# PSUM bank layout and semaphore waits of the linear-attention query phase, with evacuation of each half moved earlier and a rotating mixT buffer

A Trainium2 kernel in raw Bass, reviewed for correctness before it was run.

## The reference

~~~python
import numpy as np
import jax
import jax.numpy as jnp
def _softmax(x, axis=-1):
    return jax.nn.softmax(x, axis=axis)
def _gelu(x):
    return jax.nn.gelu(x, approximate=True)
def _silu(x):
    return jax.nn.silu(x)
def _sigmoid(x):
    return jax.nn.sigmoid(x)
def _layernorm(x, axis=-1, eps=1e-05):
    m = jnp.mean(x, axis=axis, keepdims=True)
    v = jnp.var(x, axis=axis, keepdims=True)
    return (x - m) / jnp.sqrt(v + eps)
def _scatter_add(tgt, idx, src, axis=0):
    return tgt.at[idx].add(src)
def _segment_sum(src, seg, n):
    return jax.ops.segment_sum(src, seg, n)
kernel_name = 'mk_gps_d1_gnn_r16_641b1f'
def setup_inputs(seed: int=0):
    np.random.seed(seed)
    _w = jnp.asarray
    def _rec_inputs():
        import jax
        import jax.numpy as jnp
        _gk = jax.random.key(seed)
        x = -0.0006008 + 1.001 * jax.random.normal(jax.random.fold_in(_gk, 1), (3125, 256), jnp.float32)
        src = jax.random.randint(jax.random.fold_in(_gk, 2), (50000,), 0, 3125, jnp.int32)
        dst = jnp.minimum((3125 * jax.random.uniform(jax.random.fold_in(_gk, 3), (50000,)) ** 2.0).astype(jnp.int32), 49999)
        _o = jnp.argsort(dst, stable=True)
        src = src[_o]
        dst = dst[_o]
        return (x, src, dst)
    x, src, dst = _rec_inputs()
    def _L0_gnn_setup():
        import jax, jax.numpy as jnp
        import numpy as np
        N, E, D = (625, 20000, 256)
        key = jax.random.key(seed)
        k1, k2, k3, k4 = jax.random.split(key, 4)
        x = jax.random.normal(k1, (N, D), dtype=jnp.float32)
        edge_index = jax.random.randint(k2, (2, E), 0, N, dtype=jnp.int64)
        s = 1.0 / np.sqrt(D)
        w1 = jax.random.uniform(k3, (D, D), dtype=jnp.float32, minval=-s, maxval=s)
        b1 = jnp.zeros((D,), dtype=jnp.float32)
        w2 = jax.random.uniform(k4, (D, D), dtype=jnp.float32, minval=-s, maxval=s)
        b2 = jnp.zeros((D,), dtype=jnp.float32)
        return {'x': x, 'edge_index': edge_index, 'w1': w1, 'b1': b1, 'w2': w2, 'b2': b2}
    _L0_gnn_all = _L0_gnn_setup()
    _L0_gnn_in = {k: v for k, v in _L0_gnn_all.items() if k in ('w1', 'b1', 'w2', 'b2')}
    del _L0_gnn_all
    def _L0_mix_setup():
        import jax, jax.numpy as jnp
        import numpy as np
        A, Bc, Cc = (0.5, 1.0, 1.0)
        H = 8
        EPS = 1e-12
        def _normalize(t):
            n = jnp.linalg.norm(t, axis=-1, keepdims=True)
            return t / jnp.maximum(n, EPS)
        key = jax.random.key(seed)
        ks = jax.random.split(key, 5)
        B, N, C = (8, 128, 256)
        D = C // H
        x = jax.random.normal(ks[0], (B, N, C), dtype=jnp.float32)
        Wqkv = jax.random.normal(ks[1], (3 * H * D, C), dtype=jnp.float32) * 0.02
        bqkv = jnp.zeros((3 * H * D,), dtype=jnp.float32)
        Wproj = jax.random.normal(ks[2], (C, H * D), dtype=jnp.float32) * 0.02
        bproj = jnp.zeros((C,), dtype=jnp.float32)
        temperature = jnp.ones((1, H, 1, 1), dtype=jnp.float32)
        return {'x': x, 'Wqkv': Wqkv, 'bqkv': bqkv, 'Wproj': Wproj, 'bproj': bproj, 'temperature': temperature}
    _L0_mix_all = _L0_mix_setup()
    _L0_mix_in = {k: v for k, v in _L0_mix_all.items() if k in ('Wqkv', 'bqkv', 'Wproj', 'bproj', 'temperature')}
    del _L0_mix_all
    def _L0_ffn_setup():
        import jax, jax.numpy as jnp
        import numpy as np
        B, S, H, F, E, K = (8, 256, 256, 512, 16, 2)
        EPS = 1e-05
        key = jax.random.key(seed)
        ks = jax.random.split(key, 9)
        sc = 0.02
        return {'x': jax.random.normal(ks[0], (B, S, H), dtype=jnp.float32), 'gate_w': jax.random.normal(ks[1], (H, E), dtype=jnp.float32) * sc, 'gate_b': jnp.zeros((E,), dtype=jnp.float32), 'w1': jax.random.normal(ks[2], (E, H, F), dtype=jnp.float32) * sc, 'b1': jnp.zeros((E, F), dtype=jnp.float32), 'w2': jax.random.normal(ks[3], (E, F, H), dtype=jnp.float32) * sc, 'b2': jnp.zeros((E, H), dtype=jnp.float32), 'gamma': jnp.ones((H,), dtype=jnp.float32), 'beta': jnp.zeros((H,), dtype=jnp.float32)}
    _L0_ffn_all = _L0_ffn_setup()
    _L0_ffn_in = {k: v for k, v in _L0_ffn_all.items() if k in ('gate_w', 'gate_b', 'w1', 'b1', 'w2', 'b2', 'gamma', 'beta')}
    del _L0_ffn_all
    return {'x': x, 'src': src, 'dst': dst, 'L0_gnn_w1': _L0_gnn_in['w1'], 'L0_gnn_b1': _L0_gnn_in['b1'], 'L0_gnn_w2': _L0_gnn_in['w2'], 'L0_gnn_b2': _L0_gnn_in['b2'], 'L0_mix_Wqkv': _L0_mix_in['Wqkv'], 'L0_mix_bqkv': _L0_mix_in['bqkv'], 'L0_mix_Wproj': _L0_mix_in['Wproj'], 'L0_mix_bproj': _L0_mix_in['bproj'], 'L0_mix_temperature': _L0_mix_in['temperature'], 'L0_ffn_gate_w': _L0_ffn_in['gate_w'], 'L0_ffn_gate_b': _L0_ffn_in['gate_b'], 'L0_ffn_w1': _L0_ffn_in['w1'], 'L0_ffn_b1': _L0_ffn_in['b1'], 'L0_ffn_w2': _L0_ffn_in['w2'], 'L0_ffn_b2': _L0_ffn_in['b2'], 'L0_ffn_gamma': _L0_ffn_in['gamma'], 'L0_ffn_beta': _L0_ffn_in['beta']}
def reference(x, src, dst, L0_gnn_w1, L0_gnn_b1, L0_gnn_w2, L0_gnn_b2, L0_mix_Wqkv, L0_mix_bqkv, L0_mix_Wproj, L0_mix_bproj, L0_mix_temperature, L0_ffn_gate_w, L0_ffn_gate_b, L0_ffn_w1, L0_ffn_b1, L0_ffn_w2, L0_ffn_b2, L0_ffn_gamma, L0_ffn_beta):
    import jax
    import jax.numpy as jnp
    def _L0_gnn_ref(x, edge_index, w1, b1, w2, b2):
        import jax, jax.numpy as jnp
        import numpy as np
        N, E, D = (625, 20000, 256)
        def mlp(h):
            return jax.nn.relu(h @ w1 + b1) @ w2 + b2
        row, col = (edge_index[0], edge_index[1])
        msgs = mlp(x[col])
        agg = jax.ops.segment_sum(msgs, row, num_segments=x.shape[0])
        return mlp(x + agg)
    def _L0_mix_ref(x, Wqkv, bqkv, Wproj, bproj, temperature):
        import jax, jax.numpy as jnp
        import numpy as np
        A, Bc, Cc = (0.5, 1.0, 1.0)
        H = 8
        EPS = 1e-12
        def _normalize(t):
            n = jnp.linalg.norm(t, axis=-1, keepdims=True)
            return t / jnp.maximum(n, EPS)
        B, N, C = x.shape
        D = C // H
        scale = float(D) ** 0.25
        qkv = (x @ Wqkv.T + bqkv).reshape(B, N, 3, H, D)
        qkv = jnp.transpose(qkv, (2, 0, 3, 1, 4))
        q, k, v = (qkv[0], qkv[1], qkv[2])
        q = q * scale
        v1 = jnp.concatenate([jnp.ones((B, H, N, 1), dtype=v.dtype), v], axis=-1)
        qn = _normalize(q) * (scale * temperature)
        kn = _normalize(k) * scale
        vN = v1 / N
        kv_mod = jnp.einsum('bhni,bhnj,bhne->bhije', kn, kn, vN)
        kv = jnp.einsum('bhnd,bhne->bhde', kn, vN)
        vsum = jnp.sum(vN, axis=-2)[:, :, None, :]
        y = A * jnp.einsum('bhni,bhnj,bhije->bhne', qn, qn, kv_mod) + scale ** 2 * Bc * jnp.einsum('bhnd,bhde->bhne', qn, kv) + scale ** 4 * Cc * vsum
        y_norm, y = (y[..., :1], y[..., 1:])
        y = y / y_norm
        out = jnp.transpose(y, (0, 2, 1, 3)).reshape(B, N, H * D)
        return out @ Wproj.T + bproj
    def _L0_ffn_ref(x, gate_w, gate_b, w1, b1, w2, b2, gamma, beta):
        import jax, jax.numpy as jnp
        import numpy as np
        B, S, H, F, E, K = (8, 256, 256, 512, 16, 2)
        EPS = 1e-05
        gate_logits = x @ gate_w + gate_b
        topk_vals, topk_idx = jax.lax.top_k(gate_logits, K)
        topk_w = jax.nn.softmax(topk_vals, axis=-1)
        h = jax.nn.relu(jnp.einsum('bsh,ehf->bsef', x, w1) + b1)
        expert_out = jnp.einsum('bsef,efh->bseh', h, w2) + b2
        sel = jnp.take_along_axis(expert_out, topk_idx[:, :, :, None], axis=2)
        moe = jnp.sum(topk_w[..., None] * sel, axis=2)
        y = x + moe
        mu = jnp.mean(y, axis=-1, keepdims=True)
        var = jnp.var(y, axis=-1, keepdims=True)
        return (y - mu) / jnp.sqrt(var + EPS) * gamma + beta
    edge_index = jnp.stack([src, dst])
    xn = _layernorm(x, axis=-1)
    x = x + _L0_gnn_ref(xn, edge_index, L0_gnn_w1, L0_gnn_b1, L0_gnn_w2, L0_gnn_b2) + _L0_mix_ref(xn[None], L0_mix_Wqkv, L0_mix_bqkv, L0_mix_Wproj, L0_mix_bproj, L0_mix_temperature)[0]
    x = x + _L0_ffn_ref(_layernorm(x, axis=-1)[None], L0_ffn_gate_w, L0_ffn_gate_b, L0_ffn_w1, L0_ffn_b1, L0_ffn_w2, L0_ffn_b2, L0_ffn_gamma, L0_ffn_beta)[0]
    return x
_drawn_inputs = setup_inputs
def setup_inputs(seed=0):
    import zlib
    import numpy as np
    out = dict(_drawn_inputs(seed))
    spreads = {'L0_gnn_b1': (0.0, 0.1),
     'L0_gnn_b2': (0.0, 0.1),
     'L0_mix_bqkv': (0.0, 0.313),
     'L0_mix_bproj': (0.0, 0.1),
     'L0_mix_temperature': (1.0, 0.6),
     'L0_ffn_gate_b': (0.0, 0.282),
     'L0_ffn_b1': (0.0, 0.772),
     'L0_ffn_b2': (0.0, 0.1),
     'L0_ffn_gamma': (1.0, 0.2),
     'L0_ffn_beta': (0.0, 0.1)}
    factors = {'L0_mix_Wqkv': 24.644}
    for name, (base, spread) in spreads.items():
        noise = np.random.default_rng([zlib.crc32(name.encode()), seed]).standard_normal(out[name].shape)
        drawn = base * np.exp(spread * noise) if base else spread * noise
        out[name] = jnp.asarray(drawn.astype(out[name].dtype))
    for name, factor in factors.items():
        out[name] = (out[name] * factor).astype(out[name].dtype)
    return out
~~~

## The kernel before

This version failed with a data race:

~~~text
PsumBankConflict: PSUM bank conflict (core 0): Activation READ(banks1) and the earlier PE WRITE(banks1) both use PSUM bank 2, partitions 0-31, and nothing orders them: the earlier instruction is PE instruction #1192 and engine Activation is only synchronized with PE instructions through #1189. Two engines may not access one 2048-byte PSUM bank within the same 32-partition quadrant at the same time, reads included and whether or not their bytes overlap (here partitions 0-127 on PE and 0-127 on Activation): the bank is one single-ported RAM per partition and the hardware does not arbitrate. On trn2 the NEFF runs to completion and NRT reports TRAINIUM_NC_ERROR_TYPE_PSUM_COLLISION (NRT_EXEC_COMPLETED_WITH_ERR, code 1004), a colliding read can return corrupted data and a colliding Activation or DVE write is mostly dropped; measured for every pairing of a PE write, an Activation read or write and a DVE read or write in one block, clean across quadrants and across banks. Order the two with a semaphore wait, or put them on different banks. (neuron-cc's scheduler fences such pairs, in a pass concourse does not run; Tile serializes the accesses to each PSUM bank.)
Prior Instruction I-12012 :  PE Matmult out=[dt.float32@banks1_set+250:[[1024, 128], [1, 250]]] in=[dt.float32@big_set+21521:[[32768, 32], [1, 250]], dt.float32@mid_set+1152:[[4352, 32], [1, 128]]] start_tensor_calc=True stop_tensor_calc=True tile_size=(32, 128) tile_position=(0, 0) 
[cut]
~~~

Parts that the change does not touch are left out, as marked.

~~~python
import numpy as np
import concourse.bass as bass
from concourse import mybir
from contextlib import ExitStack
F32 = mybir.dt.float32
F16 = mybir.dt.float16
BF16 = mybir.dt.bfloat16
I32 = mybir.dt.int32
I16 = mybir.dt.int16
U32 = mybir.dt.uint32
ALU = mybir.AluOpType
ACT = mybir.ActivationFunctionType
AX = mybir.AxisListType
N, D, E = 3125, 256, 50000
P, T = 125, 25
G = 5
EC = E // P
SLOT = 128
EARLY = 160
PER = 10
RING = 10
FRONT_ACT = (2, 5, 8, 11, 14)
COUNT_TILES = (2, 3, 4)
KEY_ACT = (1, 3, 5, 7, 9)
NB = T
NQ = 416
GB = 8
SETS = 3
NBATCH = NQ // GB
H, DH = 8, 32
CH = 2 * P
CHUNKS = T // 2 + 1
HALVES = 2 * CHUNKS
NX, FF = 16, 512
NT = 64
BEHIND = [[], [], [0, 1], [2, 3], [4]]
VECTOR_ADDS = (3, 4)
MAGIC = 12582912.0
MID = 1562
SCALE2 = float(DH) ** 0.5
LN_EPS = 1e-5
# ... lines 42 to 58 left out
class Chain:
# ... lines 60 to 64 left out
    def wait(self):
        self.eng.wait_ge(self.sem, self.base + self.n)
    def enter(self, i, first, per):
        self.start, self.per = self.base + self.n, per
        self.base, self.n = self.start + (i - first) * per, 0
# ... lines 70 to 193 left out
def program(nc, x, src, dst, gnn_w1, gnn_b1, gnn_w2, gnn_b2, Wqkv, bqkv, Wproj, bproj, temperature,
            gate_w, gate_b, ffn_w1, ffn_b1, ffn_w2, ffn_b2, gamma, beta, out):
    ctx = ExitStack()
    with ctx:
        def sb(name, words):
            return ctx.enter_context(nc.sbuf_tensor(name, [128, words], F32))
        def sem(name):
            return ctx.enter_context(nc.semaphore(name))
# ... lines 202 to 271 left out
        m = Region(mid, 4 * D, 10 * D)
        sel_f = m.take([4, 128])
        selT = m.take([4, 128])
        a_neg = m.take([2, 128])
# ... lines 276 to 349 left out
        b = Region(big, phase, sort_end)
        msgs = [big[:, 3 * D * k + D:3 * D * k + 2 * D] for k in range(SETS * GB)]
        hot_src = big[:, 0:SETS * GB * 3 * D].rearrange("p (a k c) -> p a k c", a=SETS, k=GB)[:, :, :, 2 * D:2 * D + 128]
        kv = b.take([2, 4, 128])
        kv_lin = b.take([2, 128])
        kv_diag = b.take([2, 128])
        gram = b.take([2, 128])
        k_total = b.take([2])
        v_total = b.take([2])
        head_block = b.take([128])
        den_const = b.take([128], BF16, parts=1)
        den_ones = b.take([CH], BF16, parts=1)
        bucket_pack = b.take([NQ // 4], parts=1)
        bucket_words = b.take([NQ // 4], I32, parts=1)
        q_lin = b.take([2, CH])
        q_sq = b.take([2, CH])
        den_terms = b.take([2, CH])
        den_rcp = b.take([2, CH])
        assert b.at <= sort_end
        b = Region(big, features, NX * 2048)
        pairs = b.take([H, 512], parts=P)
        kd = b.take([2, H, 48], parts=P)
        k_v_rows = b.take([2, 2, 257], parts=P)
        k_sq = b.take([2, 128], parts=P)
        b.at = features
        q_pairs = b.take([2, 4, CH])
        q_row = b.take([2, D], parts=P)
        mixT = b.take([2, CH])
        kvT = big[:, features:features + 1024].rearrange("p (a n) -> p a n", a=2)
        two_banks = [ctx.enter_context(nc.psum_tensor(f"banks{i}", [128, 1024], F32)) for i in range(4)]
        bank = [two_banks[i // 2][:, 512 * (i % 2):512 * (i % 2) + 512] for i in range(8)]
        def bview(i, a, c, parts=128, at=0):
            return bank[i][0:parts, at:at + a * c].rearrange("p (a c) -> p a c", a=a)
        lin_ps = [bank[2][:, 0:257], bank[3][:, 0:257]]
        diag_ps = [bank[2][:, 257:385], bank[3][:, 257:385]]
        sort_ps = bank[1][:, 0:NQ]
        ranks = bank[1][0:P, 0:EC]
        key_bank = [bank[0], bank[4]]
        kd_ps = [bank[5 + i][0:P, 0:144].rearrange("p (h d) -> p h d", h=3) for i in range(2)]
        v_sum_ps = [bank[2][:, 385:386], bank[3][:, 385:386]]
        agg_ps = [bank[4 + k // 2][:, 256 * (k % 2):256 * (k % 2) + 256] for k in range(4)]
        y_ps = [bank[0][:, CH * g:CH * g + CH] for g in range(2)]
        den_ps, q_rowsT_ps = bank[1][:, 0:CH], bank[1][:, CH:2 * CH]
        proj_ps = bview(4, 2, D, P)
        def sums_ps(h, c):
            at_ = 512 * (h % 2) + CH * (c % 2)
            return two_banks[1 if h < 2 else 3][:, at_:at_ + CH]
        def two_sums_ps(b, c):
            return two_banks[2 * b + 1][:, :].rearrange("p (h n) -> p h n", h=2)[:, :, CH * (c % 2):CH * (c % 2) + CH]
        iota_ps = bank[7][:, 0:NQ // 2].bitcast(F16)
        msg_rows = nc.dram_tensor("msg_rows", (N, D), F32).ap()
        xn2_rows = nc.dram_tensor("xn2_rows", (N, D), F32).ap()
        moe_rows = nc.dram_tensor("moe_rows", (2 * N + 2 * SLOT, D), F32).ap()
        tiled = lambda rows: rows.rearrange("(p t) c -> p t c", t=T)
        s = Semaphores(sem)
        m_out = [sem(f"m_out{j}") for j in range(G)]
        msgs_in = [sem(f"msgs_in{k}") for k in range(SETS * GB // 2)]
        tok_in = [sem(f"tok_in{k}") for k in range(4)]
        xn2_out = [sem(f"xn2_out{k}") for k in range(2)]
        y_out = [sem(f"y_out{k}") for k in range(2)]
        fin_in = [sem(f"fin_in{g}") for g in range(T // G)]
# ... lines 411 to 423 left out
        def at(t, tiles):
            return isinstance(t, int) and t in tiles
        def batch_set(n, trips=None):
            if trips is None:
                return n, n % SETS, n // SETS + 1
            return n + trips * 12, n % SETS, n // SETS + 1 + trips * (12 // SETS)
        def chunks_by_three(eng, chunk):
            chunk(1, 1, None)
            with eng.Fori(0, (CHUNKS - 4) // 3) as i:
                for r in range(3):
                    chunk(i * 3 + (2 + r), 2 + r, i)
# ... lines 435 to 437 left out
        EXTRA = [(bsum_bc, gnn_b2.partition_broadcast(P)), (bproj_bc, bproj.partition_broadcast(P)),
                 (temp_t, temperature.rearrange("a h b c -> (a h b c)").partition_broadcast(P))]
        SMALL = [(three(bqkv_bc), bqkv.partition_broadcast(3)), (three(b2_bc), gnn_b2.partition_broadcast(3)),
                 *[(gnn_b1T[:, k:k + 1], gnn_b1[128 * k:128 * k + 128].rearrange("(p o) -> p o", o=1)) for k in range(2)]]
        @block.sync
        def _(sp):
# ... lines 444 to 469 left out
            def load_expert(e):
                sp.dma_start(experts[:, e, 0:1024].rearrange("p (k f) -> p k f", k=2),
                             ffn_w1[e].rearrange("(k p) f -> p k f", p=128)).then_inc(s.w_in, 16)
                sp.dma_start(experts[:, e, 1024:2048].rearrange("p (c h) -> p c h", c=4),
                             ffn_w2[e].rearrange("(c p) h -> p c h", p=128)).then_inc(s.w_in, 16)
            early = range(-(-SETS * GB * 3 * D // 2048), phase // 2048)
            for e in early:
                sp.wait_ge(s.q_row_ok, (2048 * (e + 1) - 1) // (3 * D) + 1)
                load_expert(e)
            sp.wait_ge(s.x_ok, CHUNKS)
            sp.dma_start(b1_rows, ffn_b1.rearrange("e (c p) -> (e c) p", p=128)).then_inc(s.b1_in, 16)
            sp.wait_ge(s.agg_add, NBATCH * GB)
            for i, e in enumerate([e for e in range(NX) if e not in early]):
                if i:
# ... lines 484 to 504 left out
        def _(pool):
# ... lines 506 to 576 left out
            pool.wait_ge(s.qkv_mm, T)
            pool.tensor_copy(sel_f, sel).then_inc(s.mix_const_ok, 1)
            def k_features(t, turn):
                if turn:
# ... lines 581 to 602 left out
            for n in range(NQ):
                slot = n % (SETS * GB)
                if n >= SETS * GB:
                    pool.wait_ge(s.agg_mm, n - (SETS * GB - 1))
                pool.indirect_dma_start(msgs[slot], None, msg_rows,
                                        bass.IndirectOffsetOnAxis(edge_idx[:, n:n + 1], 0)).then_inc(msgs_in[slot // 2], 16)
            pool.wait_ge(s.agg_add, NBATCH * GB)
            pool.iota(trash, [[0, NT // 2], [SLOT, 2]], base=3 * N - MID, channel_multiplier=1,
                      allow_small_or_imprecise_dtypes=True).then_inc(s.pool_route_ok, 1)
# ... lines 612 to 647 left out
        def _(act):
# ... lines 649 to 694 left out
            def front(g, rows_follow):
                for j in range(G):
# ... lines 697 to 706 left out
                    if j < G - 1:
                        evac_xnT(g, j + 1)
                    elif not at(g, (T // G - 1,)):
                        evac_xnT(g + 1, 0)
                    early(t, 3)
                    act.wait_ge(s.qkv_mm, t + 1)
                    for half in range(2):
                        last = act.activation(qkv[:, bass.ds(t, 1), 384 * half:384 * half + 384].rearrange("p a c -> p (a c)"),
                                              bank[5 + half][0:P, 0:384], ACT.Copy)
                    last.then_inc(s.qkv_evac, 1)
                    early(t, 4)
# ... lines 718 to 731 left out
            for k in range(4):
                act.wait_ge(s.wT_mm, k + 1)
                got = bview(4 + k, 4, 128)
                if k < 3:
                    for i in range(2):
                        last = act.activation(wqkvT[:, :, (2 * k + i) * 128:(2 * k + i + 1) * 128],
                                              got[:, 2 * i:2 * i + 2, :], ACT.Copy)
                else:
                    for i in range(2):
                        last = act.activation(wprojT[:, :, i * 128:(i + 1) * 128], got[:, 2 * i:2 * i + 2, :], ACT.Copy)
                last.then_inc(s.act_chain, 1)
            act.wait_ge(s.gnn_in, 32)
# ... lines 744 to 786 left out
            def q_terms(u, g, tiles):
                half = u * 2 + g
                act.wait_ge(s.qnT_mm, half + 1)
                if not at(u, (0,)):
                    act.wait_ge(s.y_ld_mm, half - 1)
                    act.wait_ge(s.den_terms_ok, half - 1)
                    act.wait_ge(s.sel_mm, half * 8 - 8)
                act.activation(q_lin[:, g, 0:P * tiles], q_rowsT_ps[:, 0:P * tiles], ACT.Copy)
                act.activation(q_sq[:, g, 0:P * tiles], q_rowsT_ps[:, 0:P * tiles], ACT.Square).then_inc(s.q_ld_ok, 1)
            def squares_of(u, g, c, tiles):
                n = u * 8 + g * 4 + c
                for b in range(2):
                    act.wait_ge(s.sel_mm, n * 2 + b + 1)
                    if not (at(u, (0,)) and g == 0 and c < 2):
                        act.wait_ge(s.y_mm, n - 1)
                    act.activation(q_pairs[:, c % 2, 2 * b:2 * b + 2, 0:P * tiles], two_sums_ps(b, c)[:, :, 0:P * tiles],
                                   ACT.Square).then_inc(s.q_pairs_ok, 1)
            def q_half(u, g, tiles, ahead):
                nu, ng = (u, 1) if g == 0 else (u + 1, 0)
                ntiles = tiles if g == 0 else ahead
                squares_of(u, g, 1, tiles)
                if ntiles:
                    q_terms(nu, ng, ntiles)
                squares_of(u, g, 2, tiles)
                squares_of(u, g, 3, tiles)
                if ntiles:
                    squares_of(nu, ng, 0, ntiles)
            def q_chunk(u, tiles, ahead):
# ... lines 815 to 818 left out
            q_chunk(0, 2, 2)
            with act.Fori(1, CHUNKS - 2) as u:
                q_chunk(u, 2, 2)
            q_chunk(CHUNKS - 2, 2, 1)
            q_chunk(CHUNKS - 1, 1, 0)
            def xn2T_of(g, turn, j):
                t = g * G + j
                act.wait_ge(s.xn2T_mm, t + 1)
                if not (at(g, (0,)) and j < 2):
                    act.wait_ge(s.gate_mm, t - 1 if j else g * G)
                act.activation(xn2T[:, (turn + j) % 2, :, :], bview(3 + (turn + j) % 2, 2, P), ACT.Copy).then_inc(s.xn2T_ok, 1)
            def node_columns(t):
# ... lines 831 to 890 left out
        def _(dve):
# ... lines 892 to 984 left out
            dve.tensor_scalar(neg_slot_r, slot_r, -1.0, None, ALU.mult).then_inc(s.sort_key_ok, 1)
            def columns(first, place, count, per, on_act):
                for c in range(count):
                    hot_q, hot_d = col_hot[(place + c) % RING]
                    col = lambda a: a[:, bass.ds(first + c, 1)]
                    if not (isinstance(first, int) and first + c < RING):
                        dve.wait_ge(s.col_mm, first + c - (RING - 1))
                    if (place + c) % per not in on_act:
                        dve.tensor_scalar(hot_d, iota_ps[0:P, 0:128], col(slot_r), col(val_dst), ALU.is_equal, ALU.mult)
# ... lines 994 to 1037 left out
            key_tiles(dve, k_tile)
            def hot_batch(first, trips=None):
                n, turn, _ = batch_set(first, trips)
                dve.tensor_tensor(hot_src[:, turn, :, :], iota_r.unsqueeze(1).broadcast_to([128, GB, 128]),
                                  edge_loc[:, bass.ds(n * GB, GB)].unsqueeze(2).broadcast_to([128, GB, 128]),
                                  ALU.is_equal).then_inc(s.hot_src_ok, 1)
            def buckets(word):
                words = nc.values_load_multi_w_load_instructions(
                    bucket_words[:, bass.ds(word, 4)], engines=[mybir.EngineType.DVE], min_val=0, max_val=2 ** 20 - 1,
                    skip_runtime_bounds_check_because="four buckets of five bits each")[1]
                return [nc.s_assert_within((w // 32 ** k) % 32, 0, NB - 1, skip_runtime_bounds_check_because="clamped to the last bucket when packed")
                        for w in words for k in range(4)]
            def add_pair(m, half, bucket):
                dve.wait_ge(s.agg_mm, m + 2)
                for j in range(2):
                    if not at(m + j, (0,)):
                        dve.wait_ge(s.agg_add, m + j)
                    rows = node[:, bass.ds(bucket[j], 1), :].rearrange("p a c -> p (a c)")
                    dve.tensor_tensor(rows, rows, agg_ps[2 * half + j][0:P, :], ALU.add).then_inc(s.agg_add, 1)
            dve.wait_ge(s.sorted_ok, 1)
            dve.wait_ge(s.xnT_ready, T)
# ... lines 1059 to 1073 left out
            for g in range(2):
                dve.scalar_tensor_tensor(by_head(gram[:, g, :]), by_head(lin_ps[g][:, 0:128]), 0.5 / N, mask, ALU.mult, ALU.mult)
                dve.scalar_tensor_tensor(by_head(kv_lin[:, g, :]), by_head(lin_ps[g][:, 128:256]), SCALE2 / N, mask, ALU.mult, ALU.mult)
                dve.tensor_scalar(k_total[:, g:g + 1], lin_ps[g][:, 256:257], SCALE2 / N, None, ALU.mult)
            for g in range(2):
                dve.tensor_scalar(v_total[:, g:g + 1], v_sum_ps[g], SCALE2 ** 2 / N, None, ALU.mult)
            for g in range(2):
                dve.wait_ge(s.kvT_mm, g + 1)
                dve.scalar_tensor_tensor(kv[:, g, :, :], bview(4 * g, 4, 128), 1.0, pair_w.unsqueeze(2).broadcast_to([128, 4, 128]),
                                         ALU.mult, ALU.mult).then_inc(s.kv_ok, 1)
            def q_rows(u, j):
                if not at(u, (0,)):
                    dve.wait_ge(s.qnT_mm, u * 2)
                dve.tensor_tensor(
                    q_row[:, j, :].rearrange("p (h d) -> p h d", h=H),
                    qkv[:, bass.ds(u * 2 + j, 1), 0:D].rearrange("p a (h d) -> p (a h) d", h=H),
                    norm[:, bass.ds(u * 2 + j, 1), 0:H].rearrange("p a h -> p (a h)").unsqueeze(2).broadcast_to([P, H, DH]),
                    ALU.mult).then_inc(s.q_row_ok, 1)
            def den_terms_of(u, g, tiles):
                dve.wait_ge(s.gram_mm, u * 2 + g + 1)
                dve.scalar_tensor_tensor(den_terms[:, g, 0:P * tiles], den_ps[:, 0:P * tiles], k_total[:, g:g + 1],
                                         q_lin[:, g, 0:P * tiles], ALU.add, ALU.mult).then_inc(s.den_terms_ok, 1)
            def den_rcp_of(u, g, tiles):
                dve.wait_ge(s.den_mm, u * 2 + g + 1)
                dve.reciprocal(den_rcp[:, g, 0:P * tiles], den_ps[:, 0:P * tiles]).then_inc(s.den_rcp_ok, 1)
            def mix_of(u, g, tiles):
                half = u * 2 + g
                dve.wait_ge(s.y_mm, half * 4 + 4)
                dve.wait_ge(s.den_rcp_ok, half + 1)
                if not at(u, (0,)):
                    dve.wait_ge(s.proj_mm, u)
                dve.scalar_tensor_tensor(mixT[:, g, 0:P * tiles], y_ps[g][:, 0:P * tiles], v_total[:, g:g + 1],
                                         den_rcp[:, g, 0:P * tiles], ALU.add, ALU.mult).then_inc(s.mix_ok, 1)
            def kv_diagonals():
                for g in range(2):
                    dve.wait_ge(s.kvT_mm, 4)
                    chain.add(dve.scalar_tensor_tensor(a_neg[:, g, :], a_neg[:, g, :], -0.5 / N, bank[0][:, 128 * g:128 * g + 128],
                                                       ALU.mult, ALU.subtract))
                    chain.wait()
                    dve.tensor_tensor(by_head(kv_diag[:, g, :]), by_head(a_neg[:, g, :]), mask, ALU.mult)
            def add_bias(u, tiles):
                rows = x_sb[:, bass.ds(u * 2, tiles), :]
                dve.tensor_tensor(rows, rows, bsum_bc.unsqueeze(1).broadcast_to([P, tiles, D]), ALU.add).then_inc(s.bias_ok, 1)
            def add_mix(u, tiles):
                dve.wait_ge(s.proj_mm, u + 1)
                rows = x_sb[:, bass.ds(u * 2, tiles), :]
                dve.wait_ge(s.bias_ok, u + 1)
                dve.tensor_tensor(rows, rows, proj_ps[:, 0:tiles, :], ALU.add).then_inc(s.x_ok, 1)
            def q_half(u, g, tiles, ahead, first, trips):
                half = u * 2 + g
                nu, ng = (u, 1) if g == 0 else (u + 1, 0)
                ntiles = tiles if g == 0 else ahead
                adds = not (at(u, (CHUNKS - 1,)) and g == 1)
                m = half * 2 * GB + 2 * GB
                bucket = buckets(half * 4 + 4) if adds else None
                def adding(k):
                    if adds:
                        add_pair(m + 2 * k, k % 2, bucket[2 * k:2 * k + 2])
                if g and not at(u, (0,)):
                    add_mix(u - 1, 2)
                adding(0)
                if g:
                    mix_of(u, 0, tiles)
                elif at(u, (CHUNKS - 1,)):
                    mix_of(u - 1, 1, 2)
                elif not at(u, (0,)):
                    mix_of(u - 1, 1, 2)
                adding(1)
                adding(2)
                if g == 0:
                    add_bias(u, tiles)
                if g == 0 and ahead:
                    q_rows(u + 1, 0)
                adding(3)
                if adds and not (at(u, (CHUNKS - 1,)) and g == 0):
                    hot_batch(first * 4 + g * 2 + 4, trips)
                if ntiles:
                    den_terms_of(nu, ng, ntiles)
                adding(4)
                if g == 0 and ahead == 2:
                    q_rows(u + 1, 1)
                adding(5)
                adding(6)
                if ntiles:
                    den_rcp_of(nu, ng, ntiles)
                adding(7)
                if adds and not (at(u, (CHUNKS - 1,)) and g == 0):
                    hot_batch(first * 4 + g * 2 + 5, trips)
            def q_chunk(u, tiles, ahead, first, trips=None):
                for g in range(2):
                    q_half(u, g, tiles, ahead, first, trips)
            for j in range(2):
                q_rows(0, j)
            kv_diagonals()
            chain.wait()
            bucket = buckets(0)
            add_pair(0, 0, bucket[0:2])
            add_pair(2, 1, bucket[2:4])
            add_pair(4, 0, bucket[4:6])
            add_pair(6, 1, bucket[6:8])
            hot_batch(2)
            add_pair(8, 0, bucket[8:10])
            add_pair(10, 1, bucket[10:12])
            den_terms_of(0, 0, 2)
            add_pair(12, 0, bucket[12:14])
            add_pair(14, 1, bucket[14:16])
            hot_batch(3)
            den_rcp_of(0, 0, 2)
            q_chunk(0, 2, 2, 0)
            chunks_by_three(dve, lambda u, first, trips: q_chunk(u, 2, 2, first, trips))
            q_chunk(CHUNKS - 2, 2, 1, CHUNKS - 2)
            q_chunk(CHUNKS - 1, 1, 0, CHUNKS - 1)
            mix_of(CHUNKS - 1, 1, 1)
            add_mix(CHUNKS - 1, 1)
            def choose(g):
                dve.wait_ge(s.gate_mm, g * G + G)
                dve.tensor_tensor(logits, bview(5, G, NX, P), gate_b_bc.unsqueeze(1).broadcast_to([P, G, NX]),
                                  ALU.add).then_inc(s.gate_ok, 1)
                dve.wait_ge(s.gate_ok, g + 1)
                apart(dve)
                for j in range(G):
                    last = dve.max(top_val[:, j, :], logits[:, j, :])
                chain.add(last)
                chain.wait()
                apart(dve)
# ... lines 1199 to 1236 left out
            def chained_groups(g, turn):
                if isinstance(g, int):
                    second_pass(g, turn)
                else:
                    if turn == 1:
                        chain.enter(g, 1, 5)
# ... lines 1243 to 1263 left out
            for dst_, src_ in ((tiles_x, bank[7][0:P, 128:128 + NX]), (col_x, bank[7][0:NX, 192:193])):
                chain.add(dve.tensor_scalar(dst_, src_, half, 1.0 / SLOT, ALU.add, ALU.mult))
            chain.wait()
            for dst_ in (tiles_x, col_x):
# ... lines 1268 to 1278 left out
            step(dve.reduce_sum(pos_x, run_x.rearrange("p e c -> p c e"), axis=AX.X))
            step(dve.tensor_scalar(slot_qx, pos_x, -half, 1.0 / SLOT, ALU.add, ALU.mult))
            step(dve.tensor_scalar(slot_qx, slot_qx, MAGIC, None, ALU.add))
            step(dve.tensor_scalar(slot_qx, slot_qx, MAGIC, None, ALU.subtract))
# ... lines 1283 to 1315 left out
            def y_tile(i, j, expert):
# ... lines 1317 to 1320 left out
                dve.tensor_tensor(y_rows[:, j % 2, :], bank[6 + j % 2][:, 0:D],
                                  b2_x[:, bass.ds(expert, 1), :].rearrange("p a c -> p (a c)"), ALU.add).then_inc(s.y_ok, 1)
            def chosen(at_, count):
                return nc.values_load_multi_w_load_instructions(
                    tok_expert[:, bass.ds(at_, count)], engines=[mybir.EngineType.DVE], min_val=0, max_val=NX - 1,
# ... lines 1326 to 1380 left out
        def _(pe):
            mm = pe.matmul
            pe.wait_ge(s.consts, 1)
            def transpose_rows(g, j):
# ... lines 1385 to 1394 left out
                last.then_inc(s.xnT_mm, 1)
            def columns(first, place, count, values):
                for c in range(count):
                    hot_q, hot_d = col_hot[(place + c) % RING]
                    pe.wait_ge(s.col_hot_ok, first + c + 1)
                    if c in values:
                        pe.wait_ge(s.col_val_ok, values[c])
# ... lines 1402 to 1407 left out
            def front(g):
                for j in range(G):
                    t = g * G + j
                    pe.wait_ge(s.xnT_ready, t + 1)
                    if not (at(g, (0,)) and j < 2):
                        pe.wait_ge(s.h_ready, t - 1 if j >= 2 else g * G)
                    for f in range(2):
                        for k in range(2):
# ... lines 1416 to 1419 left out
                    if j < G - 1:
                        transpose_rows(g, j + 1)
                    elif not at(g, (T // G - 1,)):
                        transpose_rows(g + 1, 0)
                    if at(t, (0,)):
# ... lines 1425 to 1427 left out
                    if not at(t, (0,)):
                        pe.wait_ge(s.qkv_evac, t)
                    for half in range(2):
                        for k in range(2):
                            mm(bank[5 + half][0:P, 0:384], xnT[:, j, k, :], wqkvT[:, k, 384 * half:384 * half + 384],
                               start=k == 0, stop=False)
                        last = mm(bank[5 + half][0:P, 0:384], one_rows[:, 0:P], bias_parts[:, 384 * half:384 * half + 384],
                                  start=False, stop=True)
                    last.then_inc(s.qkv_mm, 1)
# ... lines 1437 to 1466 left out
            def heads(t, turn, g):
                pe.wait_ge(s.pairs_ok, t * 5 + (5 if g else 4))
                if g:
                    pe.wait_ge(s.pairs_too_ok, t * 3 + 3)
# ... lines 1471 to 1503 left out
            for c in range(4):
                last = pe.transpose(bview(7, 4, 128)[:, c, :], sel_f[:, c, :], ident)
            last.then_inc(s.selT_mm, 1)
            for g in range(2):
# ... lines 1508 to 1510 left out
                last.then_inc(s.kvT_mm, 1)
            def agg_pair(first, q, trips=None, mixed=None):
                n, turn, rounds = batch_set(first, trips)
                if mixed is not None:
                    pe.wait_ge(s.x_ok, mixed)
                if q == 0:
                    pe.wait_ge(s.hot_src_ok, n + 1)
                if not (at(n, (0,)) and q < 2):
                    pe.wait_ge(s.agg_add, n * GB + 2 * q - 2)
                pe.wait_ge(msgs_in[(turn * GB + 2 * q) // 2], rounds * 32)
                for k in (2 * q, 2 * q + 1):
                    slot = turn * GB + k
                    mm(agg_ps[k % 4], hot_src[:, turn, k, :], msgs[slot], start=True, stop=True,
                       skip_group_check=True).then_inc(s.agg_mm, 1)
            def q_rows_T(u, g, tiles):
                half = u * 2 + g
                pe.wait_ge(s.q_row_ok, u * 2 + tiles)
                if not (at(u, (0,)) and g == 0):
                    pe.wait_ge(s.q_ld_ok, half)
                for j in range(tiles):
                    last = pe.transpose(q_rowsT_ps[:, P * j:P * j + P], q_row[:, j, 128 * g:128 * g + 128], ident[0:P, 0:P])
                last.then_inc(s.qnT_mm, 1)
            def gram_of(u, g, tiles):
                half = u * 2 + g
                pe.wait_ge(s.q_ld_ok, half + 1)
                if not (at(u, (0,)) and g == 0):
                    pe.wait_ge(s.den_rcp_ok, half)
                mm(den_ps[:, 0:P * tiles], gram[:, g, :], q_lin[:, g, 0:P * tiles], start=True, stop=True).then_inc(s.gram_mm, 1)
            def den_of(u, g, tiles):
                out_ = den_ps[:, 0:P * tiles]
                pe.wait_ge(s.den_terms_ok, u * 2 + g + 1)
                mm(out_, head_block, den_terms[:, g, 0:P * tiles], start=True, stop=False)
                mm(out_, den_const, den_ones[:, 0:P * tiles], start=False, stop=True).then_inc(s.den_mm, 1)
            def y_terms(u, g, tiles):
                y = y_ps[g][:, 0:P * tiles]
                pe.wait_ge(s.den_rcp_ok, u * 2 + g + 1)
                if not at(u, (0,)):
                    pe.wait_ge(s.mix_ok, u * 2 + g - 1)
                mm(y, kv_lin[:, g, :], q_lin[:, g, 0:P * tiles], start=True, stop=False, skip_group_check=True)
                mm(y, kv_diag[:, g, :], q_sq[:, g, 0:P * tiles], start=False, stop=False, skip_group_check=True).then_inc(s.y_ld_mm, 1)
            def sel_of(u, g, c, tiles):
                n = u * 8 + g * 4 + c
                if not (at(u, (0,)) and g == 0 and c < 2):
                    pe.wait_ge(s.q_pairs_ok, n * 2 - 2)
                if c == 0:
                    pe.wait_ge(s.q_ld_ok, u * 2 + g + 1)
                for h in range(4):
                    last = mm(sums_ps(h, c)[:, 0:P * tiles], sel_f[32 * h:32 * h + 32, c, :], q_lin[32 * h:32 * h + 32, g, 0:P * tiles],
                              start=True, stop=True, skip_group_check=True)
                    if h % 2:
                        last.then_inc(s.sel_mm, 1)
            def y_pairs(u, g, c, tiles):
                n = u * 8 + g * 4 + c
                pe.wait_ge(s.q_pairs_ok, n * 2 + 2)
                for h in range(4):
                    last = mm(y_ps[g][32 * h:32 * h + 32, 0:P * tiles], kv[:, g, c, 32 * h:32 * h + 32], q_pairs[:, c % 2, h, 0:P * tiles],
                              start=False, stop=c == 3, skip_group_check=True)
                last.then_inc(s.y_mm, 1)
            def project(u, tiles):
                pe.wait_ge(s.mix_ok, u * 2 + 2)
                if not at(u, (CHUNKS - 1,)):
                    pe.wait_ge(s.agg_add, (u + 1) * 4 * GB + 2 * GB - 2)
                else:
                    pe.wait_ge(s.x_ok, u)
                for j in range(tiles):
                    for g in range(2):
                        last = mm(proj_ps[:, j, :], mixT[:, g, P * j:P * j + P], wprojT[:, g, :], start=g == 0, stop=g == 1)
                last.then_inc(s.proj_mm, 1)
            def q_half(u, g, tiles, ahead, first, trips):
                half = u * 2 + g
                nu, ng = (u, 1) if g == 0 else (u + 1, 0)
                ntiles = tiles if g == 0 else ahead
                sums = not (at(u, (CHUNKS - 1,)) and g == 1)
                def edges(k):
                    if sums:
                        agg_pair(first * 4 + g * 2 + 2 + k // 4, k % 4, trips, u if k == 0 and g and not at(u, (0,)) else None)
                for c in range(4):
                    if c < 3:
                        sel_of(u, g, c + 1, tiles)
                    elif ntiles:
                        sel_of(nu, ng, 0, ntiles)
                    edges(2 * c)
                    if c == 0:
                        y_terms(u, g, tiles)
                    y_pairs(u, g, c, tiles)
                    if c == 1 and ntiles:
                        gram_of(nu, ng, ntiles)
                    if c == 2 and ntiles:
                        den_of(nu, ng, ntiles)
                    edges(2 * c + 1)
                    if c == 0 and ntiles:
                        q_rows_T(nu, ng, ntiles)
                    if c == 3 and g == 0 and not at(u, (0,)):
                        project(u - 1, 2)
            def q_chunk(u, tiles, ahead, first, trips=None):
                for g in range(2):
                    q_half(u, g, tiles, ahead, first, trips)
            pe.wait_ge(s.kv_ok, 2)
            pe.wait_ge(s.selT_ok, 1)
            for g in range(2):
                for c in range(4):
                    last = mm(bank[0][:, 128 * g:128 * g + 128], selT[:, c, :], kv[:, g, c, :], start=c == 0, stop=c == 3,
                              skip_group_check=True)
                last.then_inc(s.kvT_mm, 1)
            pe.wait_ge(s.mix_const_ok, 5)
            q_rows_T(0, 0, 2)
            for q in range(4):
                agg_pair(0, q)
            agg_pair(1, 0)
            agg_pair(1, 1)
            gram_of(0, 0, 2)
            agg_pair(1, 2)
            den_of(0, 0, 2)
            agg_pair(1, 3)
            sel_of(0, 0, 0, 2)
            q_chunk(0, 2, 2, 0)
            chunks_by_three(pe, lambda u, first, trips: q_chunk(u, 2, 2, first, trips))
            q_chunk(CHUNKS - 2, 2, 1, CHUNKS - 2)
            q_chunk(CHUNKS - 1, 1, 0, CHUNKS - 1)
            project(CHUNKS - 1, 1)
            pe.wait_ge(s.agg_add, NBATCH * GB)
            pe.wait_ge(s.x_ok, CHUNKS)
            def node_columns(t):
                if t:
                    pe.wait_ge(s.nodeT_ok, t)
                for k in range(2):
                    last = pe.transpose(bview(7, 2, P)[:, k, :], node[:, t, 128 * k:128 * k + 128], ident[0:P, 0:P])
                last.then_inc(s.nodeT_mm, 1)
            def up(g, turn, j):
                t = g * G + j
                pe.wait_ge(s.nodeT_ok, t + 1)
                if not (at(g, (0,)) and j < 2):
# ... lines 1643 to 1657 left out
            def rows_of(g, turn, j):
                t = g * G + j
                pe.wait_ge(s.xn2_ok, t + 1)
                if not (at(g, (0,)) and j < 2):
                    pe.wait_ge(s.xn2T_ok, t - 1 if j else g * G)
                for k in range(2):
                    last = pe.transpose(bview(3 + (turn + j) % 2, 2, P)[:, k, :], xn2[:, turn, j, 128 * k:128 * k + 128],
# ... lines 1665 to 1675 left out
            def second_pass(g, turn):
                up(g, turn, 0)
                for j in range(G):
                    behind = [] if at(g, (0,)) else BEHIND[j]
                    if g * G + j + 2 < T:
                        node_columns(g * G + j + 2)
# ... lines 1682 to 1764 left out
INPUTS = ("x src dst L0_gnn_w1 L0_gnn_b1 L0_gnn_w2 L0_gnn_b2 L0_mix_Wqkv L0_mix_bqkv L0_mix_Wproj L0_mix_bproj "
          "L0_mix_temperature L0_ffn_gate_w L0_ffn_gate_b L0_ffn_w1 L0_ffn_b1 L0_ffn_w2 L0_ffn_b2 L0_ffn_gamma "
          "L0_ffn_beta").split()
def kernel(**inputs):
# ... lines 1769 to 1772 left out
    for name in INPUTS:
        a = np.ascontiguousarray(inputs[name])
        arrays[name] = a
        args.append(nc.dram_tensor(name, a.shape, mybir.dt.from_np(a.dtype), kind="ExternalInput").ap())
    args.append(nc.dram_tensor("out", (N, D), F32, kind="ExternalOutput").ap())
# ... lines 1778 to 1780 left out
~~~

## The change

The query phase is laid out again so that no PSUM bank is written by the tensor engine while another engine reads it. Each head's pair sums get a whole bank. The transposed queries, the gram product and the denominator take turns in bank 1, and one accumulator in bank 0 serves every half. The mix evacuation moves into the half that produces it, so bank 0 is free when the next half starts. `mixT` gets three slots, matching the loop unrolled by three, so projection can run later than the mix.

~~~diff
--- before.py
+++ after.py
@@ -373,9 +373,9 @@
         k_sq = b.take([2, 128], parts=P)
         b.at = features
         q_pairs = b.take([2, 4, CH])
         q_row = b.take([2, D], parts=P)
-        mixT = b.take([2, CH])
+        mixT = b.take([3, 2, CH])
         kvT = big[:, features:features + 1024].rearrange("p (a n) -> p a n", a=2)
         two_banks = [ctx.enter_context(nc.psum_tensor(f"banks{i}", [128, 1024], F32)) for i in range(4)]
         bank = [two_banks[i // 2][:, 512 * (i % 2):512 * (i % 2) + 512] for i in range(8)]
         def bview(i, a, c, parts=128, at=0):
@@ -387,16 +387,13 @@
         key_bank = [bank[0], bank[4]]
         kd_ps = [bank[5 + i][0:P, 0:144].rearrange("p (h d) -> p h d", h=3) for i in range(2)]
         v_sum_ps = [bank[2][:, 385:386], bank[3][:, 385:386]]
         agg_ps = [bank[4 + k // 2][:, 256 * (k % 2):256 * (k % 2) + 256] for k in range(4)]
-        y_ps = [bank[0][:, CH * g:CH * g + CH] for g in range(2)]
-        den_ps, q_rowsT_ps = bank[1][:, 0:CH], bank[1][:, CH:2 * CH]
+        y_ps = bank[0]
+        q_rowsT_ps = gram_ps = den_ps = bank[1]
         proj_ps = bview(4, 2, D, P)
-        def sums_ps(h, c):
-            at_ = 512 * (h % 2) + CH * (c % 2)
-            return two_banks[1 if h < 2 else 3][:, at_:at_ + CH]
-        def two_sums_ps(b, c):
-            return two_banks[2 * b + 1][:, :].rearrange("p (h n) -> p h n", h=2)[:, :, CH * (c % 2):CH * (c % 2) + CH]
+        sums_ps = [bank[2], bank[3], bank[6], bank[7]]
+        two_sums_ps = [two_banks[k][:, :].rearrange("p (h n) -> p h n", h=2) for k in (1, 3)]
         iota_ps = bank[7][:, 0:NQ // 2].bitcast(F16)
         msg_rows = nc.dram_tensor("msg_rows", (N, D), F32).ap()
         xn2_rows = nc.dram_tensor("xn2_rows", (N, D), F32).ap()
         moe_rows = nc.dram_tensor("moe_rows", (2 * N + 2 * SLOT, D), F32).ap()
@@ -798,9 +795,9 @@
                 for b in range(2):
                     act.wait_ge(s.sel_mm, n * 2 + b + 1)
                     if not (at(u, (0,)) and g == 0 and c < 2):
                         act.wait_ge(s.y_mm, n - 1)
-                    act.activation(q_pairs[:, c % 2, 2 * b:2 * b + 2, 0:P * tiles], two_sums_ps(b, c)[:, :, 0:P * tiles],
+                    act.activation(q_pairs[:, c % 2, 2 * b:2 * b + 2, 0:P * tiles], two_sums_ps[b][:, :, 0:P * tiles],
                                    ACT.Square).then_inc(s.q_pairs_ok, 1)
             def q_half(u, g, tiles, ahead):
                 nu, ng = (u, 1) if g == 0 else (u + 1, 0)
                 ntiles = tiles if g == 0 else ahead
@@ -1090,20 +1087,19 @@
                     norm[:, bass.ds(u * 2 + j, 1), 0:H].rearrange("p a h -> p (a h)").unsqueeze(2).broadcast_to([P, H, DH]),
                     ALU.mult).then_inc(s.q_row_ok, 1)
             def den_terms_of(u, g, tiles):
                 dve.wait_ge(s.gram_mm, u * 2 + g + 1)
-                dve.scalar_tensor_tensor(den_terms[:, g, 0:P * tiles], den_ps[:, 0:P * tiles], k_total[:, g:g + 1],
+                dve.scalar_tensor_tensor(den_terms[:, g, 0:P * tiles], gram_ps[:, 0:P * tiles], k_total[:, g:g + 1],
                                          q_lin[:, g, 0:P * tiles], ALU.add, ALU.mult).then_inc(s.den_terms_ok, 1)
             def den_rcp_of(u, g, tiles):
                 dve.wait_ge(s.den_mm, u * 2 + g + 1)
                 dve.reciprocal(den_rcp[:, g, 0:P * tiles], den_ps[:, 0:P * tiles]).then_inc(s.den_rcp_ok, 1)
-            def mix_of(u, g, tiles):
+            def mix_of(u, g, tiles, first):
                 half = u * 2 + g
                 dve.wait_ge(s.y_mm, half * 4 + 4)
-                dve.wait_ge(s.den_rcp_ok, half + 1)
-                if not at(u, (0,)):
-                    dve.wait_ge(s.proj_mm, u)
-                dve.scalar_tensor_tensor(mixT[:, g, 0:P * tiles], y_ps[g][:, 0:P * tiles], v_total[:, g:g + 1],
+                if not at(u, (0, 1, 2)):
+                    dve.wait_ge(s.proj_mm, u - 2)
+                dve.scalar_tensor_tensor(mixT[:, first % 3, g, 0:P * tiles], y_ps[:, 0:P * tiles], v_total[:, g:g + 1],
                                          den_rcp[:, g, 0:P * tiles], ALU.add, ALU.mult).then_inc(s.mix_ok, 1)
             def kv_diagonals():
                 for g in range(2):
                     dve.wait_ge(s.kvT_mm, 4)
@@ -1131,14 +1127,8 @@
                         add_pair(m + 2 * k, k % 2, bucket[2 * k:2 * k + 2])
                 if g and not at(u, (0,)):
                     add_mix(u - 1, 2)
                 adding(0)
-                if g:
-                    mix_of(u, 0, tiles)
-                elif at(u, (CHUNKS - 1,)):
-                    mix_of(u - 1, 1, 2)
-                elif not at(u, (0,)):
-                    mix_of(u - 1, 1, 2)
                 adding(1)
                 adding(2)
                 if g == 0:
                     add_bias(u, tiles)
@@ -1155,8 +1145,9 @@
                 adding(5)
                 adding(6)
                 if ntiles:
                     den_rcp_of(nu, ng, ntiles)
+                mix_of(u, g, tiles, first)
                 adding(7)
                 if adds and not (at(u, (CHUNKS - 1,)) and g == 0):
                     hot_batch(first * 4 + g * 2 + 5, trips)
             def q_chunk(u, tiles, ahead, first, trips=None):
@@ -1182,9 +1173,8 @@
             q_chunk(0, 2, 2, 0)
             chunks_by_three(dve, lambda u, first, trips: q_chunk(u, 2, 2, first, trips))
             q_chunk(CHUNKS - 2, 2, 1, CHUNKS - 2)
             q_chunk(CHUNKS - 1, 1, 0, CHUNKS - 1)
-            mix_of(CHUNKS - 1, 1, 1)
             add_mix(CHUNKS - 1, 1)
             def choose(g):
                 dve.wait_ge(s.gate_mm, g * G + G)
                 dve.tensor_tensor(logits, bview(5, G, NX, P), gate_b_bc.unsqueeze(1).broadcast_to([P, G, NX]),
@@ -1525,57 +1515,55 @@
             def q_rows_T(u, g, tiles):
                 half = u * 2 + g
                 pe.wait_ge(s.q_row_ok, u * 2 + tiles)
                 if not (at(u, (0,)) and g == 0):
-                    pe.wait_ge(s.q_ld_ok, half)
+                    pe.wait_ge(s.den_rcp_ok, half)
                 for j in range(tiles):
                     last = pe.transpose(q_rowsT_ps[:, P * j:P * j + P], q_row[:, j, 128 * g:128 * g + 128], ident[0:P, 0:P])
                 last.then_inc(s.qnT_mm, 1)
             def gram_of(u, g, tiles):
                 half = u * 2 + g
                 pe.wait_ge(s.q_ld_ok, half + 1)
-                if not (at(u, (0,)) and g == 0):
-                    pe.wait_ge(s.den_rcp_ok, half)
-                mm(den_ps[:, 0:P * tiles], gram[:, g, :], q_lin[:, g, 0:P * tiles], start=True, stop=True).then_inc(s.gram_mm, 1)
+                mm(gram_ps[:, 0:P * tiles], gram[:, g, :], q_lin[:, g, 0:P * tiles], start=True, stop=True).then_inc(s.gram_mm, 1)
             def den_of(u, g, tiles):
                 out_ = den_ps[:, 0:P * tiles]
                 pe.wait_ge(s.den_terms_ok, u * 2 + g + 1)
                 mm(out_, head_block, den_terms[:, g, 0:P * tiles], start=True, stop=False)
                 mm(out_, den_const, den_ones[:, 0:P * tiles], start=False, stop=True).then_inc(s.den_mm, 1)
             def y_terms(u, g, tiles):
-                y = y_ps[g][:, 0:P * tiles]
+                y = y_ps[:, 0:P * tiles]
                 pe.wait_ge(s.den_rcp_ok, u * 2 + g + 1)
-                if not at(u, (0,)):
-                    pe.wait_ge(s.mix_ok, u * 2 + g - 1)
+                if not (at(u, (0,)) and g == 0):
+                    pe.wait_ge(s.mix_ok, u * 2 + g)
                 mm(y, kv_lin[:, g, :], q_lin[:, g, 0:P * tiles], start=True, stop=False, skip_group_check=True)
                 mm(y, kv_diag[:, g, :], q_sq[:, g, 0:P * tiles], start=False, stop=False, skip_group_check=True).then_inc(s.y_ld_mm, 1)
             def sel_of(u, g, c, tiles):
                 n = u * 8 + g * 4 + c
-                if not (at(u, (0,)) and g == 0 and c < 2):
-                    pe.wait_ge(s.q_pairs_ok, n * 2 - 2)
+                if not (at(u, (0,)) and g == 0 and c == 0):
+                    pe.wait_ge(s.q_pairs_ok, n * 2)
                 if c == 0:
                     pe.wait_ge(s.q_ld_ok, u * 2 + g + 1)
                 for h in range(4):
-                    last = mm(sums_ps(h, c)[:, 0:P * tiles], sel_f[32 * h:32 * h + 32, c, :], q_lin[32 * h:32 * h + 32, g, 0:P * tiles],
+                    last = mm(sums_ps[h][:, 0:P * tiles], sel_f[32 * h:32 * h + 32, c, :], q_lin[32 * h:32 * h + 32, g, 0:P * tiles],
                               start=True, stop=True, skip_group_check=True)
                     if h % 2:
                         last.then_inc(s.sel_mm, 1)
             def y_pairs(u, g, c, tiles):
                 n = u * 8 + g * 4 + c
                 pe.wait_ge(s.q_pairs_ok, n * 2 + 2)
                 for h in range(4):
-                    last = mm(y_ps[g][32 * h:32 * h + 32, 0:P * tiles], kv[:, g, c, 32 * h:32 * h + 32], q_pairs[:, c % 2, h, 0:P * tiles],
+                    last = mm(y_ps[32 * h:32 * h + 32, 0:P * tiles], kv[:, g, c, 32 * h:32 * h + 32], q_pairs[:, c % 2, h, 0:P * tiles],
                               start=False, stop=c == 3, skip_group_check=True)
                 last.then_inc(s.y_mm, 1)
-            def project(u, tiles):
+            def project(u, first, tiles):
                 pe.wait_ge(s.mix_ok, u * 2 + 2)
                 if not at(u, (CHUNKS - 1,)):
-                    pe.wait_ge(s.agg_add, (u + 1) * 4 * GB + 2 * GB - 2)
+                    pe.wait_ge(s.agg_add, (u + 1) * 4 * GB + 4 * GB - 2)
                 else:
                     pe.wait_ge(s.x_ok, u)
                 for j in range(tiles):
                     for g in range(2):
-                        last = mm(proj_ps[:, j, :], mixT[:, g, P * j:P * j + P], wprojT[:, g, :], start=g == 0, stop=g == 1)
+                        last = mm(proj_ps[:, j, :], mixT[:, first % 3, g, P * j:P * j + P], wprojT[:, g, :], start=g == 0, stop=g == 1)
                 last.then_inc(s.proj_mm, 1)
             def q_half(u, g, tiles, ahead, first, trips):
                 half = u * 2 + g
                 nu, ng = (u, 1) if g == 0 else (u + 1, 0)
@@ -1600,9 +1588,9 @@
                     edges(2 * c + 1)
                     if c == 0 and ntiles:
                         q_rows_T(nu, ng, ntiles)
                     if c == 3 and g == 0 and not at(u, (0,)):
-                        project(u - 1, 2)
+                        project(u - 1, first - 1, 2)
             def q_chunk(u, tiles, ahead, first, trips=None):
                 for g in range(2):
                     q_half(u, g, tiles, ahead, first, trips)
             pe.wait_ge(s.kv_ok, 2)
@@ -1626,9 +1614,9 @@
             q_chunk(0, 2, 2, 0)
             chunks_by_three(pe, lambda u, first, trips: q_chunk(u, 2, 2, first, trips))
             q_chunk(CHUNKS - 2, 2, 1, CHUNKS - 2)
             q_chunk(CHUNKS - 1, 1, 0, CHUNKS - 1)
-            project(CHUNKS - 1, 1)
+            project(CHUNKS - 1, CHUNKS - 1, 1)
             pe.wait_ge(s.agg_add, NBATCH * GB)
             pe.wait_ge(s.x_ok, CHUNKS)
             def node_columns(t):
                 if t:
~~~

## The check

The check is the build for the chip, then a run in the instruction-level simulator with its race detector on. The run must end, and the outputs must be finite and agree with the reference within bounds. The ways it can end:

A. it passes
B. a data race: two accesses to the same memory (SBUF, PSUM or DRAM) that nothing orders, a PSUM bank conflict among them
C. a semaphore race: a wait that different increments can meet, or an increment or clear that is not ordered with a wait and can change what the wait sees
D. deadlock or hang: instructions wait on each other for ever, whether the build finds the cycle, the simulator stops, or the run times out
E. NaN or inf turns up in an output or on the way
F. wrong values: finite, but they differ from the reference by more than the check allows
G. a read of memory that was never written or still holds another tile's data, or an access out of bounds
H. the build refuses the kernel: no space, an operand or instruction that the hardware rules do not allow, or a check of the builder such as low-precision accumulation
I. the chip stops the program with an error

## The review, before the run

The order of checking is banks first, then counts over the trips, then space and numerics. Here half = 2u+g and n = 4·half+c.

**Banks 2, 3, 6, 7 (`sums_ps`).** PE writes and ACT squares. `sel_of` now waits `q_pairs_ok, n * 2`, so both squares of n-1 have finished reading before any of the four banks is rewritten. ACT may read banks 2 and 3 after the h=1 increment while PE writes 6 and 7, which are different banks. The four row tiles go to four banks. Only n=0 skips the wait. Safe.

**Bank 1.** The chain is closed step by step:
- `q_rows_T` waits `den_rcp_ok, half`, so the previous denominator has been read.
- `gram_of` waits `q_ld_ok, half + 1`, so ACT has read the transposes.
- `den_of` waits `den_terms_ok`, so DVE has read the gram.
- `den_rcp_of` waits `den_mm`.

The wait dropped from `gram_of` is covered by the one in `q_rows_T`, earlier on PE.

**Bank 0.** `y_terms` waits `mix_ok, u * 2 + g`, meaning every earlier half is evacuated. `mix_of` waits `y_mm, half * 4 + 4`. Only one accumulation group is open, and its start covers all 128 partitions and the same columns. The first use follows `den_rcp_ok` 1, which DVE raises after `kv_diagonals` has read bank 0.

**Banks 4 and 5.** `project(u-1)` runs after `edges(7)` of (u,0). The last pair in bank 4 is messages 32u+28 and 32u+29, added when `agg_add` reaches 32u+30. The new wait gives 32u + 32 - 2 = 32u+30, exact. The next write to bank 4 is `edges(0)` of (u,1), which waits `x_ok` u. For project(11) the value is 414 of 416, reached by `adding(6)` of half 24. project(12) waits `x_ok` 12.

**`mixT` slots.** Chunks are 0, 1, three trips of 2..4 plus 3i, then 11 and 12. In the loop u = 3i+first, so `first % 3` equals u mod 3 on both engines, including `first - 1`. Chunk 10 writes slot 4%3 = 1, and project(10, 10) reads slot 10%3 = 1. Slot reuse needs project(u-3), which is `proj_mm` u-2, exactly the wait. At u=2 the register wait is for 0, harmless because slot 2 is fresh.

**Removed `den_rcp_ok` wait in `mix_of`.** `y_terms` of the same half waits that semaphore on PE, and `y_mm` carries the order back to DVE. `den_rcp_of(nu, ng)` just before it writes the other g slot.

**Deadlock.** DVE reaches mix(half) after `adding(6)` and `den_rcp_of(half+1)`. PE issues `den_of(half+1)`, `edges(6)` and `y_pairs` c=3 before it needs that mix. `adding(7)` comes after the mix and PE's `edges(7)` after `y_pairs`, so no cycle forms. `q_rows_T(half+1)` needs `den_rcp` of half, done by DVE one half earlier. `add_mix(u-1)` needs project(u-1), whose two waits DVE has already met. ACT's `y_mm, n - 1` is issued before the sel it waits on.

**Tail.** In half 25 `adds` and `ntiles` are off, and `mix_of(12, 1)` runs inside the half, so the separate call is rightly gone. mix totals 26, x_ok 13, agg_add 416. Later phases wait `agg_add` and `x_ok`, and PE has already observed `q_pairs_ok` and `mix_ok`, so all banks are quiet.

**Space.** q_pairs 2000 + q_row 512 + mixT 1500 = 4012 words. The K-phase buffers in the same region took 6148. The enlarged `mixT` lies over `pairs`, whose PE reads precede every `y_mm`. The expert loads that overwrite it wait `x_ok, CHUNKS`.

**Numerics and shapes.** The formulas are unchanged. The one-tile chunk writes and reads columns 0:125 only. `two_sums_ps[b]` is [128, 2, 512], matching the two-head output slice.

**Least trust.** The later second-pass and expert code is mostly not shown. The earlier run stopped at the first `sel_of` with c=1, so a same-bank overlap there would not yet have surfaced. Within the changed area, the zero-valued wait and the transitive `den_rcp` order deserve a second look; both close.

Chances: A 76%, B 10%, C 1%, D 4%, E 1%, F 4%, G 2%, H 1%, I 1%.
Forecast: A

## The result

The version passed the check. It also gave the right result on a Trainium2 chip.

## Why

**What the earlier run decides.** The version before stopped on bank 2: Activation reads it and PE matmul #1192 writes it, with Activation synchronized only through #1189. The PE write is at column 250, so it is `sel_of` with odd c. In PE order `sel_of(0, 0, 0, 2)` comes directly before c=1 of the first `q_half`. If #1192 is the first matmul of that c=1 call, the c=0 matmuls are #1188 to #1191, and h=1, which raises `sel_mm`, is #1189. Two column halves of one bank had served as two buffers, but PE and ACT may not access one bank and quadrant at the same time, whatever the columns. The Trainium skill states this on its page "PSUM — Partial Sum Buffer".

**Banks 2, 3, 6, 7.** `sums_ps` now gives each h one whole bank with no c in the address. `pe.wait_ge(s.q_pairs_ok, n * 2)` holds `sel_of` until both squares of n-1 are done. With the earlier `n * 2 - 2`, PE could write while ACT still read, and over the same columns.

**Bank 0.** `y_terms` waits `mix_ok, u * 2 + g`, so mixes 0 to half-1 have read the bank. The old wait, `u * 2 + g - 1`, left the mix of half-1 free to read while PE wrote the other columns. By the code that is a second bank conflict, which the earlier run stopped too soon to report.

**Bank 4.** `edges(6)` of (u,0) puts messages 32u+28 and 32u+29 there. `project(u-1)` follows `edges(7)` and waits 32u + 4·8 - 2 = 32u+30. The old term `2 * GB - 2` gave 32u+14. The strongest bound PE then held came from `edges(7)`, 32u+28, so the last two sums could have been overwritten before DVE added them. That is a third conflict, and the earlier run did not reach it either. The next writer, `edges(0)` of (u,1), waits `x_ok` u.

**Bank 1.** The transposes, the gram product and the denominator now use the same columns. Each rewrite waits for the reader before it: `den_rcp_ok, half`, then `q_ld_ok, half + 1`, then `den_terms_ok`. Calling `gram_of` before `q_rows_T`, or `den_of` before `gram_of`, would leave PE waiting for a count that the later call has to lead to.

**`mixT`.** The loop runs u = 3i + first, so `first % 3` equals u mod 3 and `first - 1` names the chunk before. Reuse of a slot waits `proj_mm, u - 2`, which means projections 0 to u-3. Two slots chosen by `first % 2` would fail at the trip edge (not run): chunk 4 (first=4) would write slot 0, but its projection runs in chunk 5 (first=2), where `first - 1` names slot 1.

**Same-engine read of `den_rcp`.** `mix_of` lost its own `den_rcp_ok` wait. PE's `y_terms` waits `den_rcp_ok` for that half before the matmuls that lead to `y_mm`, and DVE waits `y_mm`, so the write is ordered through PE.

**Place of `mix_of`.** On DVE it stands after `adding(6)`. On PE, `edges(6)` stands before `y_pairs` c=3. `edges(6)` in (u,0) waits `agg_add` 32u+26, which `adding(4)` supplies. Had `mix_of` stood ahead of `adding(4)`, DVE would wait for `y_pairs` c=3 while PE, held at `edges(6)`, waited for DVE: a deadlock (not run).

**Not settled.** No run isolates one edit. That the bank 0 and bank 4 changes were each needed rests on reading the waits. The cost in time of the tighter waits is not shown.

## On a chip

Here the chip run also gave the right result, so nothing stays open for that run. A single run does not try every timing, and by the skill's PSUM page colliding accesses are neither arbitrated nor stalled, so what protects other timings is the chain of waits in the code.

## The review in hindsight

The forecast was right. The step that decided it was treating each bank as one resource and naming the wait between its last reader and its next writer. Examples are `q_pairs_ok, n * 2` for the sums and "The new wait gives 32u + 32 - 2 = 32u+30, exact" for bank 4. Checking `first % 3` against u mod 3 through the loop and the two trailing chunks closed the slot question. The transitive order of `den_rcp` through PE closed the one same-engine read that had lost its wait.

One thin spot is the remark that a same-bank overlap "would not yet have surfaced". The review made it about the later code, which is mostly not shown. Comparing old and new waits shows two such places inside the query phase as well, bank 0 (`u * 2 + g - 1`) and bank 4 (32u+14), both corrected by this change. Saying so would have shown that the change repairs more than the reported conflict.

## What to carry to other kernels

Splitting a PSUM bank by columns does not make two buffers when one engine writes and another reads: count buffers in whole banks per quadrant, make each writer wait for the last reader of the bank, and check that any two engines' accesses to it are ordered, reads against reads included. A race report may name one conflict out of several, as here, so when repairing one, walk every bank of the phase and compare the wait's number with the index of the last read. When a rotating buffer's slot is chosen by the place in an unrolled loop body, check that its slot count divides the unroll, or a slot at the trip edge can come round too soon. When an evacuation moves earlier, place it in code order against the other engine's waits and look for a cycle.
